# A change to a kernel

A Trainium2 kernel in Tile for eight cores. Each change is traced through the code before it is run; then its result is given, and at the end why.

## The inputs

From the reference program:

~~~python
kernel_name = 'mk_conv_preact_d1_conv_nchw128_9bf02f'
def setup_float32(seed: int = 0):
    np.random.seed(seed)
    _w = jnp.asarray
    def _rec_inputs():
        import jax
        import jax.numpy as jnp
        _gk = jax.random.key(0)
        x = -0.000296 + 1 * jax.random.normal(jax.random.fold_in(_gk, 1), (160, 128, 32, 32), jnp.float32)
        return x
    x = _rec_inputs()
    def _L0_conv_setup():
        import jax, jax.numpy as jnp
        import numpy as np
        N = 5
        IN_CH = 128
        OUT_CH = 128
        K = 3
        STRIDE = 1
        PAD = 1
        RES_DENOS = (3.0, 5.0)
        def _ste_floor(v):
            return v + jax.lax.stop_gradient(jnp.floor(v) - v)
        key = jax.random.key(0)
        kx, ku = jax.random.split(key)
        D = IN_CH * OUT_CH * K * K
        x = jax.random.normal(kx, (160, IN_CH, 32, 32), dtype=jnp.float32)
        U = jax.random.normal(ku, (N, D), dtype=jnp.float32) * jnp.sqrt(2.0 / D).astype(jnp.float32)
        return {'x': x, 'U': U}
    _L0_conv_all = _L0_conv_setup()
    _L0_conv_in = {k: v for k, v in _L0_conv_all.items() if k in ('U', )}
    del _L0_conv_all
    return {
        "x": x,
        "L0_conv_U": _L0_conv_in["U"],
    }
def setup_inputs():
    return {k: jnp.asarray(v).astype(jnp.bfloat16) for k, v in setup_float32(0).items()}
~~~

## The kernel

This version passes the check below.

~~~python
import concourse.bass as bass
import concourse.tile as tile
from concourse import mybir
from concourse.libnrt import get_dma_mask_from_physical, logical_to_physical_core_id, PhysicalAddress
from concourse.masks import make_identity
BF = mybir.dt.bfloat16
F32 = mybir.dt.float32
ET = mybir.EngineType
ALU = mybir.AluOpType
ACTF = mybir.ActivationFunctionType
AX = mybir.AxisListType
N_ARMS = 256
COUNTS = (4, 4, 5, 5, 5)
SLOTS = 4
MAGIC = 1.5 * 2.0**23
AHEAD = 6
def input_shard_spec():
    return {}
POS = [(s, p) for s in range(5) for p in range(COUNTS[s])]
FIRST = [sum(COUNTS[:s]) for s in range(5)]
N_POS = len(POS)
def image_of(rank, j):
    s, p = POS[j]
    shared = 7 * COUNTS[s]
    q = shared + p if rank == 0 else 7 * p + rank - 1
    if q >= 32:
        return None
    return 5 * q + s
OWN = sum(image_of(0, j) is not None for j in range(N_POS))
MSGS = [([0], 0, 0), ([0], 1, 1), ([1], None, 2), ([2], None, 3), ([3], None, 4)]
for _j in range(4, N_POS, 2):
    MSGS.append(([j for j in (_j, _j + 1) if j < N_POS], None, (5, 6, 0, 3)[(_j // 2 + 2) % 4]))
N_SEM = 7
def kernel(tc, ins, outs):
    nc = tc.nc
    x_d = ins["x"].rearrange("b c h w -> c b (h w)")
    u_d = ins["L0_conv_U"].rearrange("n (o k) -> n o k", o=128)
    u_flat = ins["L0_conv_U"].rearrange("n k -> (n k)")
    out_d = outs[0].rearrange("b c h w -> c b (h w)")
    share = 5 * 128 * 1152 // 8
    with (
        tc.sbuf_pool(name="keep", bufs=1) as keep,
        tc.sbuf_pool(name="work", bufs=3) as work,
        tc.psum_pool(name="ps_t", bufs=3) as ps_t,
        tc.psum_pool(name="ps_c", bufs=4) as ps_c,
        tc.psum_pool(name="ps_s", bufs=1) as ps_s,
        tc.manual_schedule(engines={ET.PE, ET.Activation, ET.DVE, ET.SP, ET.Pool}),
    ):
        recv = {
            (r, k): keep.tile([128, 2048], BF, name=f"recv_{r}_{k}")
            for r in range(1, 8)
            for k in range(SLOTS)
        }
        every = keep.tile([2, 8, 1], F32, name="every")
        xt = [keep.tile([128, 2048], BF, name=f"x_{i}") for i in range((N_POS + 1) // 2)]
        def part(t, j, h=None):
            at = 1024 * (j % 2)
            return t[:, at : at + 1024] if h is None else t[:, at + 512 * h : at + 512 * h + 512]
        def xs(j, h=None):
            return part(xt[j // 2], j, h)
        ut = [keep.tile([128, 1152], BF, name=f"u_{s}") for s in range(5)]
        wt = [keep.tile([128, 9, 128], BF, name=f"w_{s}") for s in range(5)]
        xp = [keep.tile([128, 34, 34], BF, name=f"xp_{i}") for i in range(4)]
        piece = keep.tile([128, share // 128], BF, name="piece")
        with tc.collective(
            replica_groups=[list(range(8))],
            shared_outs=[t[:] for t in recv.values()] + [every[:]],
            sems=7 * N_SEM + 3,
        ) as cc:
            arrived = lambda r, m: cc.sems[(r - 1) * N_SEM + MSGS[m][2]]
            ack = cc.sems[7 * N_SEM : 7 * N_SEM + 2]
            every_sem = cc.sems[7 * N_SEM + 2]
            def load(js, us=(), ranged=False, ranks=range(8)):
                for arm in tc.SwitchCoreId([ET.SP], n=N_ARMS):
                    r = arm.logical % 8
                    if ranged:
                        mine = u_flat[r * share : (r + 1) * share].rearrange("(p f) -> p f", p=128)
                        nc.sync.dma_start(out=piece[:], in_=mine)
                    if r not in ranks:
                        continue
                    if r:
                        for s in us:
                            nc.sync.dma_start(out=ut[s][:], in_=u_d[s])
                    for j in js:
                        b = image_of(r, j)
                        if b is not None:
                            nc.sync.dma_start(out=xs(j), in_=x_d[:, b, :])
            load([0], ranged=True)
            nc.sync.dma_start(out=ut[0][:], in_=u_d[0])
            load([1])
            warm = keep.tile([128, 512], BF, name="warm")
            nc.vector.memset(warm[:], 0.0)
            fifth = keep.tile([2, 128], F32, name="fifth")
            nc.vector.memset(fifth[:], 1.0 / 15.0)
            half = keep.tile([128, 1], F32, name="half")
            nc.vector.memset(half[:], -0.5 + 2.0**-20)
            eps = keep.tile([128, 1], F32, name="eps")
            nc.vector.memset(eps[:], 1e-5)
            gmask = keep.tile([128, 128], F32, name="gmask")
            nc.vector.memset(gmask[:], 0.25)
            for t in xp:
                nc.vector.memset(t[:, 0:34:33, :], 0.0)
                nc.vector.memset(t[:, :, 0:34:33], 0.0)
            ident = keep.tile([128, 128], BF, name="ident")
            make_identity(nc, ident[:])
            g3 = gmask[:].rearrange("p (g k) -> p g k", k=4)
            nc.gpsimd.affine_select(
                out=g3, in_=g3, pattern=[[-4, 32], [0, 4]], compare_op=ALU.is_ge,
                fill=0.0, base=0, channel_multiplier=1,
            )
            nc.gpsimd.affine_select(
                out=g3, in_=g3, pattern=[[4, 32], [0, 4]], compare_op=ALU.is_ge,
                fill=0.0, base=3, channel_multiplier=-1,
            )
            for s in range(2, 5):
                nc.gpsimd.memset(ut[s][:].bitcast(F32), 0.0)
            root = keep.tile([128, 1], F32, name="root")
            nc.scalar.activation(out=root[:], in_=eps[:], func=ACTF.Sqrt)
            def warm_up(n):
                for _ in range(n):
                    pd = ps_c.tile([128, 512], F32, name="ps")
                    nc.tensor.matmul(pd[:], lhsT=warm[:, :128], rhs=warm[:], start=True, stop=True)
            u3 = [u[:].rearrange("p (i t) -> p i t", t=9) for u in ut]
            turned, scaled = {}, {}
            def w_turn(s, c):
                pw = ps_t.tile([128, 3, 128], F32, name="pw")
                for t in range(3):
                    nc.tensor.matmul(pw[:, t, :], lhsT=u3[s][:, :, 3 * c + t], rhs=ident[:], start=True, stop=True)
                turned[s, c] = pw
            def w_scale(s, a, b, on_dve=False):
                tf = work.tile([128, b - a, 128], F32, name="tf")
                src = turned[s, a // 3][:, a % 3 : a % 3 + b - a, :]
                if on_dve:
                    nc.vector.tensor_scalar(
                        out=tf[:], in0=src, scalar1=inv[:], scalar2=half[:], op0=ALU.mult, op1=ALU.add
                    )
                else:
                    nc.scalar.activation(out=tf[:], in_=src, func=ACTF.Identity, bias=half[:], scale=inv[:])
                scaled[s, a] = tf
            def w_round(s, a, b):
                tf = scaled.pop((s, a))
                nc.vector.tensor_scalar(
                    out=wt[s][:, a:b, :], in0=tf[:], scalar1=MAGIC, scalar2=-MAGIC, op0=ALU.add, op1=ALU.add
                )
            def bn(j, mv, i):
                st = work.tile([128, 2, 6], F32, name="st")
                for h in range(2):
                    nc.vector.bn_stats(out=st[:, h, :], in_=xs(j, h))
                nc.vector.bn_aggr(out=mv[:, i, :], in_=st[:])
                nc.vector.scalar_tensor_tensor(
                    out=mv[:, i, 1:2], in0=mv[:, i, 0:1], scalar=mv[:, i, 0:1], in1=mv[:, i, 1:2],
                    op0=ALU.mult, op1=ALU.add,
                )
            def spread(mv, n):
                pg = ps_s.tile([128, n, 2], F32, name="pt")
                nc.tensor.matmul(pg[:], lhsT=gmask[:], rhs=mv[:], start=True, stop=True)
                return pg
            def norm_of(pg, n):
                gm = work.tile([128, n, 2], F32, name="gm")
                nc.vector.tensor_copy(out=gm[:], in_=pg[:])
                var = work.tile([128, n], F32, name="var")
                for i in range(n):
                    nc.vector.scalar_tensor_tensor(
                        out=var[:, i : i + 1], in0=gm[:, i, 0:1], scalar=gm[:, i, 0:1], in1=gm[:, i, 1:2],
                        op0=ALU.mult, op1=ALU.subtract,
                    )
                nc.vector.tensor_scalar(
                    out=var[:], in0=var[:], scalar1=0.0, scalar2=-1.0, op0=ALU.min, op1=ALU.mult
                )
                std = work.tile([128, n], F32, name="std")
                nc.scalar.activation(out=std[:], in_=var[:], func=ACTF.Sqrt, bias=eps[:])
                rstd = work.tile([128, n], F32, name="rstd")
                nc.vector.reciprocal(out=rstd[:], in_=std[:])
                nb = work.tile([128, n], F32, name="nb")
                nc.vector.scalar_tensor_tensor(
                    out=nb[:], in0=gm[:, :, 0], scalar=-1.0, in1=rstd[:], op0=ALU.mult, op1=ALU.mult
                )
                return [(rstd[:, i : i + 1], nb[:, i : i + 1]) for i in range(n)]
            def normalise(j, ab, rows=(0, 32), on_dve=False):
                a, b = rows
                out = xp[j % len(xp)][:, 1 + a : 1 + b, 1:33]
                src = xs(j)[:, 32 * a : 32 * b].rearrange("p (h w) -> p h w", w=32)
                if on_dve:
                    nc.vector.tensor_scalar(
                        out=out, in0=src, scalar1=ab[0], scalar2=ab[1], op0=ALU.mult, op1=ALU.add
                    )
                else:
                    nc.scalar.activation(out=out, in_=src, func=ACTF.Identity, bias=ab[1], scale=ab[0])
            warm_up(9)
            mm = keep.tile([128, 2], BF, name="mm")
            folds = []
            for i, op in enumerate((ALU.max, ALU.min)):
                fold = keep.tile([128, 360], BF, name=f"fold_{i}")
                nc.vector.tensor_tensor(out=fold[:], in0=piece[:, :360], in1=piece[:, 360:], op=op)
                folds.append(fold)
            for i, op in enumerate((ALU.max, ALU.min)):
                nc.vector.tensor_reduce(out=mm[:, i : i + 1], in_=folds[i][:], axis=AX.X, op=op, negate=i == 1)
            pt = ps_c.tile([2, 128], F32, name="ps")
            nc.tensor.matmul(pt[:], lhsT=mm[:], rhs=ident[:], start=True, stop=True)
            rm = keep.tile([2, 1], F32, name="rm")
            nc.vector.tensor_reduce(out=rm[:], in_=pt[:], axis=AX.X, op=ALU.max)
            cc.remote_dma_broadcast_einops(every[:], rm[:], remote_sem=every_sem, repeat="R p f -> S p R f")
            cc.wait_inc(every_sem, 16, acquire=[every[:]])
            for j in range(N_POS):
                if any(image_of(r, j) is None for r in range(8)):
                    nc.gpsimd.memset(xs(j).bitcast(F32), 0.0)
            nc.vector.memset(ut[1][:, :2], 0.0)
            nc.sync.dma_start(out=ut[1][:], in_=u_d[1])
            load([2, 3])
            load(range(4, OWN), ranks=[0])
            mv0 = keep.tile([128, 1, 2], F32, name="mv0")
            bn(0, mv0, 0)
            warm_up(2)
            for c in range(3):
                w_turn(0, c)
            pg = spread(mv0, 1)
            norm = {0: norm_of(pg, 1)[0]}
            normalise(0, norm[0], (0, 17), on_dve=True)
            normalise(0, norm[0], (17, 32))
            warm_up(4)
            top = keep.tile([2, 1], F32, name="top")
            nc.vector.tensor_reduce(out=top[:], in_=every[:].rearrange("p r f -> p (r f)"), axis=AX.X, op=ALU.max)
            pr = ps_c.tile([128, 1], F32, name="ps")
            nc.tensor.matmul(pr[:], lhsT=fifth[:], rhs=top[:], start=True, stop=True)
            warm_up(3)
            s2 = keep.tile([128, 1], F32, name="s2")
            inv = keep.tile([128, 1], F32, name="inv")
            nc.vector.reciprocal(out=inv[:], in_=pr[:])
            w_scale(0, 0, 1, on_dve=True)
            w_scale(0, 1, 3)
            w_round(0, 0, 1)
            w_scale(0, 3, 6)
            w_round(0, 1, 3)
            w_scale(0, 6, 9)
            w_round(0, 3, 6)
            w_round(0, 6, 9)
            nc.vector.tensor_copy(out=s2[:], in_=pr[:])
            before = [[] for _ in range(2 * N_POS)]
            amid = [[] for _ in range(2 * N_POS)]
            after = [[] for _ in range(2 * N_POS)]
            box = {}
            def at(where, k, f, *a, **kw):
                where[k].append(lambda: f(*a, **kw))
            def bn_into(js, i):
                if i == 0:
                    box[js[0]] = work.tile([128, len(js), 2], F32, name="mv")
                bn(js[i], box[js[0]], i)
            def finish(js):
                pg = spread(box[js[0]], len(js))
                for j, ab in zip(js, norm_of(pg, len(js))):
                    norm[j] = ab
            def norm_late(j):
                normalise(j, norm[j])
            def gated_load(js, us=(), ranks=range(8)):
                nc.vector.memset(ut[us[0]][:, :2] if us else xs(js[0])[:, :2], 0.0)
                load(js, us, ranks=ranks)
            at(before, 0, bn_into, [1], 0)
            at(before, 1, finish, [1])
            at(before, 1, norm_late, 1)
            at(before, 1, bn_into, [2, 3], 0)
            at(before, 2, bn_into, [2, 3], 1)
            at(before, 3, finish, [2, 3])
            at(before, 3, norm_late, 2)
            at(before, 4, norm_late, 3)
            for j in range(4, N_POS, 2):
                js = [i for i in (j, j + 1) if i < N_POS]
                k = 2 * j - 4
                for i in range(len(js)):
                    at(before, k + i, bn_into, js, i)
                at(amid, k + 2, finish, js)
                at(amid, k + 2, norm_late, j)
                if len(js) > 1:
                    at(before, k + 3, norm_late, j + 1)
            for s in range(1, 5):
                for c in range(3):
                    k = 2 * FIRST[s] - 6 + c
                    at(before, k, w_turn, s, c)
                    at(before, k, w_scale, s, 3 * c, 3 * c + 3)
                    at(before, k + 1, w_round, s, 3 * c, 3 * c + 3)
            others = range(1, 8)
            at(after, 0, gated_load, [4, 5], (), others)
            at(after, 1, gated_load, [6], (2,), others)
            at(after, 2, gated_load, [7, 8])
            at(after, 4, gated_load, [9], (3,))
            at(after, 6, gated_load, [10, 11])
            at(after, 8, gated_load, [12], (4,))
            k = 10
            for js in ([13, 14], [15, 16], [17], [18, 19], [20, 21], [22]):
                at(after, k, gated_load, js)
                k += 2 * len(js)
            for j in range(N_POS):
                s, _ = POS[j]
                pad = xp[j % len(xp)]
                for h in range(2):
                    for f in before[2 * j + h]:
                        f()
                    ps = ps_c.tile([128, 512], F32, name="ps")
                    for t in range(9):
                        if t == 5:
                            for f in amid[2 * j + h]:
                                f()
                        dy, dx = divmod(t, 3)
                        nc.tensor.matmul(
                            ps[:].rearrange("p (h w) -> p h w", w=32), lhsT=wt[s][:, t, :],
                            rhs=pad[:, 16 * h + dy : 16 * h + dy + 16, dx : dx + 32],
                            start=t == 0, stop=t == 8,
                        )
                    nc.vector.scalar_tensor_tensor(
                        out=xs(j, h), in0=ps[:], scalar=s2[:], in1=xs(j, h), op0=ALU.mult, op1=ALU.add
                    )
                    for f in after[2 * j + h]:
                        f()
            def held(r, m):
                return [j for j in MSGS[m][0] if image_of(r, j) is not None]
            def span(t, r, m):
                js, h = held(r, m), MSGS[m][1]
                if h is not None:
                    return part(t, js[0], h)
                return t[:, 1024 * (js[0] % 2) : 1024 * (js[-1] % 2) + 1024]
            def store(t, r, js, h):
                bs = [image_of(r, j) for j in js]
                if h is not None:
                    nc.sync.dma_start(out=out_d[:, bs[0], 512 * h : 512 * h + 512], in_=part(t, js[0], h))
                elif len(bs) == 2 and bs[1] > bs[0]:
                    nc.sync.dma_start(
                        out=out_d[:, bs[0] : bs[1] + 1 : bs[1] - bs[0], :],
                        in_=t[:].rearrange("p (k n) -> p k n", k=2),
                    )
                else:
                    for j, b in zip(js, bs):
                        nc.sync.dma_start(out=out_d[:, b, :], in_=part(t, j))
            def bank(j):
                return j // 4
            for arm in tc.SwitchCoreId([ET.Pool, ET.SP], n=N_ARMS):
                me = arm.logical % 8
                chip = arm.logical - me
                phys = lambda rank: PhysicalAddress.from_phys(
                    logical_to_physical_core_id(chip + rank, arm.node_id_4), node_id=arm.node_id_4
                )
                if me:
                    to = phys(0)
                    mask = get_dma_mask_from_physical(arm.pa.phys, to.phys)
                    owned = 1
                    for m, (js, h, _) in enumerate(MSGS):
                        if not held(me, m):
                            continue
                        if bank(js[0]) > owned:
                            owned = bank(js[0])
                            cc.wait_inc(ack[owned % 2], 1, block_collective=True)
                        cc.remote_dma(
                            span(recv[me, js[0] // 2 % SLOTS], me, m), span(xt[js[0] // 2], me, m),
                            remote_sem=arrived(me, m), pid=to.pnc, routing_id=to.rid, dma_engine_mask=mask,
                        )
                else:
                    cc.wait_entry_barrier(synchronizes=[recv[1, 0][:]])
                    for m, (js, h, _) in enumerate(MSGS):
                        for j in held(0, m):
                            store(xt[j // 2], 0, [j], h)
                        for r in range(1, 8):
                            mine = held(r, m)
                            if not mine:
                                continue
                            t = recv[r, js[0] // 2 % SLOTS]
                            frm = phys(r)
                            mask = get_dma_mask_from_physical(frm.phys, arm.pa.phys)
                            cc.wait_inc(arrived(r, m), mask.bit_count(), acquire=[span(t, r, m)])
                            store(t, r, mine, h)
                            done, last = bank(js[0]), bank(N_POS - 1)
                            ends = m + 1 == len(MSGS) or bank(MSGS[m + 1][0][0]) > done
                            later = [j for j in range(N_POS) if bank(j) == done + 2 and image_of(r, j) is not None]
                            if ends and later:
                                back = get_dma_mask_from_physical(arm.pa.phys, frm.phys)
                                slots = (0, 1) if done % 2 == 0 else (2, 3)
                                cc.remote_sem_update(
                                    ack[done % 2], pid=frm.pnc, routing_id=frm.rid,
                                    dma_engine_mask=back & -back, release=[recv[r, k][:] for k in slots],
                                )
~~~

## The check

Each version is built for the chip and then run in the instruction-level simulator with its race detector on. The run must end, and the outputs must be finite and agree with the reference within bounds. A version can fail by a data race, a semaphore race, a deadlock, NaN or inf, wrong values, a read of memory that it has not written, or a refusal by the build. The simulator fills memory that was never written with NaN and refuses most reads of bytes that still belong to an earlier tile. Tile gives a tile its slot at its first write; tiles of one tag take their slots in the order in which the code first writes them, while other ready work may be reordered; a deadlock over slots is found when the kernel is built.

## Change 1, to the kernel above

~~~diff
--- before.py
+++ after.py
@@ -70,28 +70,31 @@
             arrived = lambda r, m: cc.sems[(r - 1) * N_SEM + MSGS[m][2]]
             ack = cc.sems[7 * N_SEM : 7 * N_SEM + 2]
             every_sem = cc.sems[7 * N_SEM + 2]
-            def load(js, us=(), ranged=False, ranks=range(8)):
-                for arm in tc.SwitchCoreId([ET.SP], n=N_ARMS):
+            def load(js, us=(), ranged=False, eng=nc.sync):
+                queue = ET.SP if eng is nc.sync else ET.Activation
+                for arm in tc.SwitchCoreId([queue], n=N_ARMS):
                     r = arm.logical % 8
                     if ranged:
                         mine = u_flat[r * share : (r + 1) * share].rearrange("(p f) -> p f", p=128)
-                        nc.sync.dma_start(out=piece[:], in_=mine)
-                    if r not in ranks:
-                        continue
-                    if r:
-                        for s in us:
-                            nc.sync.dma_start(out=ut[s][:], in_=u_d[s])
+                        eng.dma_start(out=piece[:], in_=mine)
+                    for s in us:
+                        if r:
+                            eng.dma_start(out=ut[s][:], in_=u_d[s])
+                        else:
+                            eng.dma_start(out=ut[s][:1, :32], in_=u_d[s, :1, :32])
                     for j in js:
                         b = image_of(r, j)
                         if b is not None:
-                            nc.sync.dma_start(out=xs(j), in_=x_d[:, b, :])
+                            eng.dma_start(out=xs(j), in_=x_d[:, b, :])
+                        else:
+                            eng.dma_start(out=xs(j)[:1, :32], in_=x_d[:1, 0, :32])
             load([0], ranged=True)
             nc.sync.dma_start(out=ut[0][:], in_=u_d[0])
             load([1])
             warm = keep.tile([128, 512], BF, name="warm")
             nc.vector.memset(warm[:], 0.0)
-            fifth = keep.tile([2, 128], F32, name="fifth")
-            nc.vector.memset(fifth[:], 1.0 / 15.0)
+            ones2 = keep.tile([2, 128], BF, name="ones2")
+            nc.vector.memset(ones2[:], 1.0)
             half = keep.tile([128, 1], F32, name="half")
             nc.vector.memset(half[:], -0.5 + 2.0**-20)
             eps = keep.tile([128, 1], F32, name="eps")
@@ -103,6 +106,8 @@
                 nc.vector.memset(t[:, :, 0:34:33], 0.0)
             ident = keep.tile([128, 128], BF, name="ident")
             make_identity(nc, ident[:])
+            ident15 = keep.tile([128, 128], BF, name="ident15")
+            nc.vector.tensor_scalar(out=ident15[:], in0=ident[:], scalar1=15.0, scalar2=None, op0=ALU.mult)
             g3 = gmask[:].rearrange("p (g k) -> p g k", k=4)
             nc.gpsimd.affine_select(
                 out=g3, in_=g3, pattern=[[-4, 32], [0, 4]], compare_op=ALU.is_ge,
@@ -125,7 +130,7 @@
             def w_turn(s, c):
                 pw = ps_t.tile([128, 3, 128], F32, name="pw")
                 for t in range(3):
-                    nc.tensor.matmul(pw[:, t, :], lhsT=u3[s][:, :, 3 * c + t], rhs=ident[:], start=True, stop=True)
+                    nc.tensor.matmul(pw[:, t, :], lhsT=u3[s][:, :, 3 * c + t], rhs=ident15[:], start=True, stop=True)
                 turned[s, c] = pw
             def w_scale(s, a, b, on_dve=False):
                 tf = work.tile([128, b - a, 128], F32, name="tf")
@@ -176,16 +181,11 @@
                     out=nb[:], in0=gm[:, :, 0], scalar=-1.0, in1=rstd[:], op0=ALU.mult, op1=ALU.mult
                 )
                 return [(rstd[:, i : i + 1], nb[:, i : i + 1]) for i in range(n)]
-            def normalise(j, ab, rows=(0, 32), on_dve=False):
-                a, b = rows
-                out = xp[j % len(xp)][:, 1 + a : 1 + b, 1:33]
-                src = xs(j)[:, 32 * a : 32 * b].rearrange("p (h w) -> p h w", w=32)
-                if on_dve:
-                    nc.vector.tensor_scalar(
-                        out=out, in0=src, scalar1=ab[0], scalar2=ab[1], op0=ALU.mult, op1=ALU.add
-                    )
-                else:
-                    nc.scalar.activation(out=out, in_=src, func=ACTF.Identity, bias=ab[1], scale=ab[0])
+            def normalise(j, ab):
+                nc.scalar.activation(
+                    out=xp[j % len(xp)][:, 1:33, 1:33], in_=xs(j).rearrange("p (h w) -> p h w", w=32),
+                    func=ACTF.Identity, bias=ab[1], scale=ab[0],
+                )
             warm_up(9)
             mm = keep.tile([128, 2], BF, name="mm")
             folds = []
@@ -197,6 +197,8 @@
                 nc.vector.tensor_reduce(out=mm[:, i : i + 1], in_=folds[i][:], axis=AX.X, op=op, negate=i == 1)
             pt = ps_c.tile([2, 128], F32, name="ps")
             nc.tensor.matmul(pt[:], lhsT=mm[:], rhs=ident[:], start=True, stop=True)
+            st0 = keep.tile([128, 2, 6], F32, name="st0")
+            nc.vector.bn_stats(out=st0[:, 0, :], in_=xs(0, 0))
             rm = keep.tile([2, 1], F32, name="rm")
             nc.vector.tensor_reduce(out=rm[:], in_=pt[:], axis=AX.X, op=ALU.max)
             cc.remote_dma_broadcast_einops(every[:], rm[:], remote_sem=every_sem, repeat="R p f -> S p R f")
@@ -206,38 +208,63 @@
                     nc.gpsimd.memset(xs(j).bitcast(F32), 0.0)
             nc.vector.memset(ut[1][:, :2], 0.0)
             nc.sync.dma_start(out=ut[1][:], in_=u_d[1])
-            load([2, 3])
-            load(range(4, OWN), ranks=[0])
+            load(range(2, OWN))
+            nc.vector.bn_stats(out=st0[:, 1, :], in_=xs(0, 1))
             mv0 = keep.tile([128, 1, 2], F32, name="mv0")
-            bn(0, mv0, 0)
-            warm_up(2)
+            nc.vector.bn_aggr(out=mv0[:, 0, :], in_=st0[:])
+            nc.vector.scalar_tensor_tensor(
+                out=mv0[:, 0, 1:2], in0=mv0[:, 0, 0:1], scalar=mv0[:, 0, 0:1], in1=mv0[:, 0, 1:2],
+                op0=ALU.mult, op1=ALU.add,
+            )
             for c in range(3):
                 w_turn(0, c)
+            warm_up(2)
             pg = spread(mv0, 1)
-            norm = {0: norm_of(pg, 1)[0]}
-            normalise(0, norm[0], (0, 17), on_dve=True)
-            normalise(0, norm[0], (17, 32))
             warm_up(4)
-            top = keep.tile([2, 1], F32, name="top")
+            var0 = keep.tile([128, 1], F32, name="var0")
+            nc.vector.scalar_tensor_tensor(
+                out=var0[:], in0=pg[:, 0, 0:1], scalar=pg[:, 0, 0:1], in1=pg[:, 0, 1:2],
+                op0=ALU.mult, op1=ALU.subtract,
+            )
+            nc.vector.tensor_scalar(out=var0[:], in0=var0[:], scalar1=0.0, scalar2=-1.0, op0=ALU.min, op1=ALU.mult)
+            mean0 = keep.tile([128, 1], F32, name="mean0")
+            nc.vector.tensor_copy(out=mean0[:], in_=pg[:, 0, 0:1])
+            std0 = keep.tile([128, 1], F32, name="std0")
+            nc.scalar.activation(out=std0[:], in_=var0[:], func=ACTF.Sqrt, bias=eps[:])
+            top = keep.tile([2, 1], BF, name="top")
             nc.vector.tensor_reduce(out=top[:], in_=every[:].rearrange("p r f -> p (r f)"), axis=AX.X, op=ALU.max)
             pr = ps_c.tile([128, 1], F32, name="ps")
-            nc.tensor.matmul(pr[:], lhsT=fifth[:], rhs=top[:], start=True, stop=True)
-            warm_up(3)
-            s2 = keep.tile([128, 1], F32, name="s2")
+            nc.tensor.matmul(pr[:], lhsT=ones2[:], rhs=top[:], start=True, stop=True)
+            warm_up(4)
+            rstd0 = keep.tile([128, 1], F32, name="rstd0")
+            nc.vector.reciprocal(out=rstd0[:], in_=std0[:])
+            nb0 = keep.tile([128, 1], F32, name="nb0")
+            nc.vector.tensor_scalar(
+                out=xp[0][:, 1:18, 1:33], in0=xs(0)[:, : 17 * 32].rearrange("p (h w) -> p h w", w=32),
+                scalar1=mean0[:], scalar2=rstd0[:], op0=ALU.subtract, op1=ALU.mult,
+            )
             inv = keep.tile([128, 1], F32, name="inv")
             nc.vector.reciprocal(out=inv[:], in_=pr[:])
             w_scale(0, 0, 1, on_dve=True)
             w_scale(0, 1, 3)
             w_round(0, 0, 1)
+            nc.vector.scalar_tensor_tensor(
+                out=nb0[:], in0=mean0[:], scalar=-1.0, in1=rstd0[:], op0=ALU.mult, op1=ALU.mult
+            )
             w_scale(0, 3, 6)
             w_round(0, 1, 3)
             w_scale(0, 6, 9)
             w_round(0, 3, 6)
+            nc.scalar.activation(
+                out=xp[0][:, 18:33, 1:33], in_=xs(0)[:, 17 * 32 :].rearrange("p (h w) -> p h w", w=32),
+                func=ACTF.Identity, bias=nb0[:], scale=rstd0[:],
+            )
             w_round(0, 6, 9)
-            nc.vector.tensor_copy(out=s2[:], in_=pr[:])
+            s2 = keep.tile([128, 1], F32, name="s2")
+            nc.vector.tensor_scalar(out=s2[:], in0=pr[:], scalar1=1.0 / 15.0, scalar2=None, op0=ALU.mult)
+            norm = {}
             before = [[] for _ in range(2 * N_POS)]
             amid = [[] for _ in range(2 * N_POS)]
-            after = [[] for _ in range(2 * N_POS)]
             box = {}
             def at(where, k, f, *a, **kw):
                 where[k].append(lambda: f(*a, **kw))
@@ -251,9 +278,8 @@
                     norm[j] = ab
             def norm_late(j):
                 normalise(j, norm[j])
-            def gated_load(js, us=(), ranks=range(8)):
-                nc.vector.memset(ut[us[0]][:, :2] if us else xs(js[0])[:, :2], 0.0)
-                load(js, us, ranks=ranks)
+            def late_load(js, us=()):
+                load(js, us, eng=nc.scalar)
             at(before, 0, bn_into, [1], 0)
             at(before, 1, finish, [1])
             at(before, 1, norm_late, 1)
@@ -277,17 +303,10 @@
                     at(before, k, w_turn, s, c)
                     at(before, k, w_scale, s, 3 * c, 3 * c + 3)
                     at(before, k + 1, w_round, s, 3 * c, 3 * c + 3)
-            others = range(1, 8)
-            at(after, 0, gated_load, [4, 5], (), others)
-            at(after, 1, gated_load, [6], (2,), others)
-            at(after, 2, gated_load, [7, 8])
-            at(after, 4, gated_load, [9], (3,))
-            at(after, 6, gated_load, [10, 11])
-            at(after, 8, gated_load, [12], (4,))
-            k = 10
-            for js in ([13, 14], [15, 16], [17], [18, 19], [20, 21], [22]):
-                at(after, k, gated_load, js)
-                k += 2 * len(js)
+            for j in range(OWN, N_POS):
+                at(before, 2 * j - 14, late_load, [j])
+            for s, k in ((2, 5), (3, 9), (4, 15)):
+                at(before, k, late_load, [], [s])
             for j in range(N_POS):
                 s, _ = POS[j]
                 pad = xp[j % len(xp)]
@@ -308,8 +327,6 @@
                     nc.vector.scalar_tensor_tensor(
                         out=xs(j, h), in0=ps[:], scalar=s2[:], in1=xs(j, h), op0=ALU.mult, op1=ALU.add
                     )
-                    for f in after[2 * j + h]:
-                        f()
             def held(r, m):
                 return [j for j in MSGS[m][0] if image_of(r, j) is not None]
             def span(t, r, m):
~~~

### Trace

1. Hunks in order.
- `load`: an `eng` argument (SP or Activation) replaces `ranks`; absent images and rank 0's `us` get one-row, 32-element filler DMAs into `xs(j)` and `ut[s]`.
- `fifth` (F32) becomes `ones2` (BF, 1.0).
- `ident15` = 15 * `ident`, used as `rhs` in `w_turn`.
- `normalise` loses `rows` and `on_dve`.
- `st0`: image 0's `bn_stats` is split around `rm` and the exchange.
- `load(range(2, OWN))` replaces two loads.
- Image 0's normalisation is written inline: `var0`, `mean0`, `std0`, `rstd0`, `nb0`, reading `pg` in PSUM.
- `top` is BF; `pr` is the full range; `warm_up(4)` follows it; `s2` = `pr`/15; `norm = {}`.
- `after` and `gated_load` go; `late_load` on Activation goes into `before`.

2. Load coverage. `OWN`: rank 0 has `shared` 28 for s = 0, 1, so q is 28..31, and 35 for s >= 2, so None; OWN = 8. Ranks 1 to 7 have q = 7p + rank - 1. At p = 4, q = 28..34, so ranks 5 to 7 are None at j = 12, 17 and 22. `load(range(2, OWN))` covers 2..7, all present on every rank. `late_load` covers 8..22 at k = 2j-14: j=8 at 2, j=15 at 16, j=22 at 30. The first `bn_into` reads come at 12 (j=8), 24 (j=15, second of its pair, 2*14-4+1 = 25) and 40 (j=22). Each load precedes its read in the code.

3. Is any absent image left unwritten? `nc.gpsimd.memset(xs(j).bitcast(F32), 0.0)` remains for every j with an absent rank, that is j = 8..22, in code before the late loads. The filler then rewrites 64 bytes of partition 0. Rank 0's `ut[2..4]` keep their Pool memset, and the filler `ut[s][:1, :32]` lands on top. These are same-tile overlaps, which Tile orders by tracked write-after-write dependencies. All contents are finite, and `held` keeps absent images out of the stores.

4. U loads: s = 2, 3, 4 at k = 5, 9, 15. `w_turn` runs at 2*8-6 = 10, 2*13-6 = 20 and 2*18-6 = 30. The data is requested earlier each time. Filler source `u_d[s, :1, :32]` is [1, 32], matching its destination; `x_d[:1, 0, :32]` is likewise [1, 32]. A plain DMA issued from Activation is legal HWDGE. Could Activation block for ever there? Its data waits are only for Pool memsets, and Pool waits only for the range exchange, whose producers all come earlier.

5. Scale arithmetic. Before: `pr` = range/15, `inv` = 15/range, and `w_scale` multiplies u. Now `pr` = range, `inv` = 1/range, and `pw` = 15u. 15 is exact in BF, and the product accumulates in FP32. `s2` is range/15. `top` in BF loses nothing: the values come from BF `mm` through a selecting transpose, and max does not sum. Both matmul operands are BF and K = 2 on both sides. The values agree up to rounding.

6. `ident15` is written on DVE after `make_identity` and read first in `w_turn(0, c)`. `ones2`, `st0` and `mean0` are all written before they are read. `norm[0]` has no reader left: `norm_late` is called with 1 onwards, after `finish` sets each entry. `after` has no remaining use.

7. PSUM slots. Tag `ps` in `ps_c` has 4 slots. After `pr` come four warm tiles; if slots go strictly in turn, the fourth wants `pr`'s slot, while `s2` still reads `pr` later in the code. Is this a cycle? `s2` follows `w_round(0, 6, 9)` on DVE, which needs `w_scale` on Activation, which needs `turned` and `inv`; every matmul behind these (`w_turn`, `spread`, `pr`) precedes the warm matmuls on PE. So at worst PE stalls at the fourth warm matmul until `s2` completes, and no instruction before `s2` needs a later PE result. That is lost time only.

8. Image 0's padded tile: DVE writes `xp[0][:, 1:18, 1:33]` from 17*32 elements, and Activation writes `18:33` from 15 rows. Together they cover rows 1..32 once. DVE computes (x - mean)*rstd; Activation uses `bias=nb0` = -mean*rstd and `scale=rstd0`. `nb0` is written before the activation. The formulas match.

9. `var0` operands. The removed path began with `nc.vector.tensor_copy(out=gm[:], in_=pg[:])` and then used `gm` in SBUF. The new one is
`out=var0[:], in0=pg[:, 0, 0:1], scalar=pg[:, 0, 0:1], in1=pg[:, 0, 1:2]`.
`pg` comes from `ps_s`, a PSUM pool. Here `in0` and `in1` are both tensor inputs from PSUM. The Trainium skill's PSUM page states that a VectorE instruction may take at most one tensor input from PSUM, and that with two the second reads as zeros without an error; a pointer scalar does not count. So `scalar` is allowed, but `in0` with `in1` breaks the rule.

10. What would follow if nothing refused it? `in1` = 0 gives mean² >= 0; `min` with 0 and times -1 gives 0; `std0` = sqrt(1e-5) = 0.00316 and `rstd0` is about 316 in place of about 1. Image 0's convolution would be some 316 times too large on every rank: finite and wrong. `norm_of` keeps its `gm` copy, so later images are unaffected. The printed lines do not show whether a builder check stops the operand pair first.

11. Of the other PSUM readers, `mean0`, `inv` and `s2` each have one PSUM input. SBUF growth is small: `ident15` 256 bytes, `ones2` 256 in place of 512, and a handful of tiny tiles.

12. Weighing. Loads, slots, scales and fillers close. The `var0` instruction uses an operand pair that the hardware rules forbid, on every schedule. The build meets it first, so a refusal is the likeliest outcome; wrong values follow if it gets through to a faithful model. A build and simulator that both ignore the rule would let the version pass, since the intended arithmetic is right.

Verdict before the run: the build refuses it (chance of passing: 36 in 100).

### Result

The version was refused by the build.

~~~text
ValueError: I-2591: both tensor inputs of this Vector instruction are in PSUM, and the engine takes the second as zeros. Copy one of them to SBUF first
I-2591 was traced at kernel.py:269
~~~

## Trying a fix

Step 9 found this fault: I-2591 at kernel.py:269 is the `var0` instruction, whose `in0` and `in1` both come from `pg`. Copying `mean0` first and using it as `in0` and `scalar` leaves one PSUM input; no other printed Vector instruction pairs two.

~~~diff
--- before.py
+++ after.py
@@ -222,12 +222,12 @@
             pg = spread(mv0, 1)
             warm_up(4)
+            mean0 = keep.tile([128, 1], F32, name="mean0")
+            nc.vector.tensor_copy(out=mean0[:], in_=pg[:, 0, 0:1])
             var0 = keep.tile([128, 1], F32, name="var0")
             nc.vector.scalar_tensor_tensor(
-                out=var0[:], in0=pg[:, 0, 0:1], scalar=pg[:, 0, 0:1], in1=pg[:, 0, 1:2],
+                out=var0[:], in0=mean0[:], scalar=mean0[:], in1=pg[:, 0, 1:2],
                 op0=ALU.mult, op1=ALU.subtract,
             )
             nc.vector.tensor_scalar(out=var0[:], in0=var0[:], scalar1=0.0, scalar2=-1.0, op0=ALU.min, op1=ALU.mult)
-            mean0 = keep.tile([128, 1], F32, name="mean0")
-            nc.vector.tensor_copy(out=mean0[:], in_=pg[:, 0, 0:1])
             std0 = keep.tile([128, 1], F32, name="std0")
             nc.scalar.activation(out=std0[:], in_=var0[:], func=ACTF.Sqrt, bias=eps[:])
~~~

`mean0` is an exact F32 copy, so the variance is unchanged and only `in1` remains in PSUM. No tile or instruction is added. The remaining risk was hidden behind the refusal: if slots go strictly in turn, the fourth warm tile after `pr` must wait for `s2`, and the late loads on Activation now get built and run. Neither shows a cycle in the code, so a pass is likely. Chance of passing: 80 in 100.

The patched version passed the check.

The run confirms that the build accepts the moved `mean0` copy and that the rest of the change passes with it; the patched version was not run on a chip. The patch cures the fault and adds no instruction. It gives up only the freedom to form `var0` before `mean0`. The forecast's "must wait for `s2`", like the stall in step 7, supposes that `ps` slots are taken strictly in turn, which the run does not show.

## Why change 1 failed

The deciding rule is stated by the Trainium skill's PSUM page and printed in the message: a Vector instruction may take at most one tensor input from PSUM, and a second is read as zeros. A pointer scalar does not count.

Before the change, image 0 went through `norm_of`, whose `nc.vector.tensor_copy(out=gm[:], in_=pg[:])` moved the statistics to SBUF first. Later images still take that path; the inlined `var0` instruction took both `in0` and `in1` straight from `pg`.

On a chip. The build refuses this version, so no program exists and nothing reaches a chip.

The trace in hindsight. Step 9 decided it, and the refusal settles the doubt left in steps 10 and 12, whether the build catches the pair.

One number in step 2 is false: "24 (j=15" should be 25, as the bracket beside it works out: 2*14-4 = 24 is j=14's read and j=15 follows one later. The load at 16 still precedes it. Step 4 is loose where it has Pool wait for the range exchange: `cc.wait_inc(every_sem, 16, acquire=[every[:]])` holds no engine; later uses of `every` wait for the count, and the Pool memsets do not use `every`, so that count does not hold back the Pool memsets; its conclusion that Activation does not block stands.

Step 10's wrong values, a standard deviation of 0.00316 and a factor of about 316, were not run, nor was step 12's build that ignores the rule. The slot, load and scale findings of steps 2 to 8 concern lines that the patched version keeps, and its pass is consistent with them without testing any of them alone. No second fault showed.

To carry over. When a change inlines a helper that copied a PSUM tile to SBUF, check each Vector instruction now reading that tile directly: at most one tensor input may lie in PSUM, a pointer scalar aside.
